# A change to a kernel

A Trainium2 kernel in raw Bass. Each change is traced through the code before it is run; then its result is given, and at the end why.

## The inputs

From the reference program:

~~~python
kernel_name = 'mk_audio_tower_d1_tok_audfeat512_r4_58e2a1'
~~~

The reference program's inputs, by name, type and shape:

~~~text
x: float32 [64, 750, 2]
L0_tok_W: float32 [256, 128]
L0_tok_b: float32 [128]
L0_tok_gamma: float32 [128]
L0_tok_beta: float32 [128]
L0_attn_W_dq: float32 [128, 64]
L0_attn_W_uq: float32 [64, 128]
L0_attn_W_qr: float32 [64, 16]
L0_attn_W_dkv: float32 [128, 85]
L0_attn_W_ukv: float32 [85, 256]
L0_attn_W_kr: float32 [128, 16]
L0_attn_W_o: float32 [128, 128]
L0_attn_q_ln_g: float32 [64]
L0_attn_q_ln_b: float32 [64]
L0_attn_kv_ln_g: float32 [85]
L0_attn_kv_ln_b: float32 [85]
L0_ffn_Wuz: float32 [256, 128]
L0_ffn_buz: float32 [256]
L0_ffn_Wwz: float32 [256, 256]
L0_ffn_bwz: float32 [256]
L0_ffn_Wur: float32 [256, 128]
L0_ffn_bur: float32 [256]
L0_ffn_Wwr: float32 [256, 256]
L0_ffn_bwr: float32 [256]
L0_ffn_Wu: float32 [256, 128]
L0_ffn_bu: float32 [256]
L0_ffn_Ww: float32 [256, 256]
L0_ffn_bw: float32 [256]
L0_ffn_Wo: float32 [128, 256]
L0_ffn_bo: float32 [128]
~~~

## The kernel

This version passes the check below. Parts that the changes do not touch are left out, as marked.

~~~python
from contextlib import ExitStack
import numpy as np
import concourse.bass as bass
from concourse import mybir
F32 = mybir.dt.float32
BF16 = mybir.dt.bfloat16
ALU = mybir.AluOpType
ACT = mybir.ActivationFunctionType
AX_X = mybir.AxisListType.X
B = 64
T = 10
NT = T // 2
D = 128
HEADS, DH, R = 8, 16, 2
HD = DH + R
QR = HEADS * R
DQ, DKV = D // 2, 2 * D // 3
H = 256
KC = H // 128
# ... lines 20 to 23 left out
LAT = 2 * DKV + QR
KVR = DKV + QR
TOKW = 0
# ... lines 27 to 38 stand in the diff
ROWS_KV = 112
WX = 0
WH = WX + 3 * H
WO = WH + 3 * KC * H
PACK_G = WO + KC * D
RG, ZG, CG = range(3)
GROUPS = [[0], [1, 2], [3, 4]]
XF = 2 * len(GROUPS[0]) + 1
KEYS = [[(0, 2)], [(0, 4)], [(0, 3), (3, 6)], [(0, 4), (4, 8)], [(0, 3), (3, 6), (6, 10)]]
# ... lines 48 to 54 stand in the diff
    ("xg_turn", 1), ("r_x", 1), ("c_x", 1), ("r", 2, 0), ("r", 2, 1), ("z_x", 1), ("z", 2), ("c", 2, 0), ("c", 2, 1),
    ("proj", 2), ("h1_turn", 2), ("lat", 2), ("c_turn", 2), ("k", 2), ("q", 2), ("v", 2), ("r", 3, 0), ("r", 3, 1),
# ... lines 57 to 61 left out
    ("c", 7, 1), ("mix", 4), ("h2", 4), ("xg_turn", 4), ("out", 2), ("r_x", 4),
    ("c_x", 4), ("r", 8, 0), ("r", 8, 1), ("z_x", 4), ("z", 8), ("c", 8, 0), ("c", 8, 1), ("out", 3), ("out", 4, 0),
# ... lines 64 to 70 stand in the diff
    ("h1T", 2), ("ckvT", 2), ("cqT", 2), ("k", 2), ("v", 2), ("exp", 2), ("tr", 3, 0), ("tr", 3, 1), ("tz", 3),
    ("tc", 3, 0), ("tc", 3, 1), ("onT", 2), ("xg", 2), ("h2h", 2), ("xgT", 2), ("ot", 0), ("tr", 4, 0), ("tr", 4, 1),
# ... lines 73 to 75 left out
    ("tc", 7, 1), ("exp", 4), ("onT", 4), ("xg", 4), ("h2h", 4), ("xgT", 4), ("ot", 2), ("tr", 8, 0), ("tr", 8, 1),
    ("tz", 8), ("tc", 8, 0), ("tc", 8, 1), ("ot", 3), ("ot", 4, 0), ("tr", 9, 0), ("tr", 9, 1), ("tz", 9),
# ... lines 78 to 90 stand in the diff
    ("reduce", 3, 0), ("prod", 3, 1), ("reduce", 3, 1), ("softmax", 3), ("rh", 5, 0), ("rh", 5, 1), ("keep", 5),
    ("move", 5, 0), ("hs", 5, 0), ("move", 5, 1), ("hs", 5, 1), ("pn", 3), ("stats_gru", 3), ("o", 1), ("rh", 6, 0),
# ... lines 93 to 95 left out
    ("stats_gru", 4), ("o", 2), ("rh", 8, 0), ("rh", 8, 1), ("keep", 8), ("move", 8, 0), ("hs", 8, 0), ("move", 8, 1),
    ("hs", 8, 1), ("o", 3), ("o", 4, 0), ("rh", 9, 0), ("rh", 9, 1), ("keep", 9), ("move", 9, 0), ("hs", 9, 0),
# ... lines 98 to 111 stand in the diff
        def bank(name):
            return ctx.enter_context(nc.psum_tensor(name, [128, 512], F32))
        def sem(name):
            return ctx.enter_context(nc.semaphore(name))
# ... lines 116 to 155 stand in the diff
        prod = sb("prod", [128, NT, T, HEADS, HD])
        sc = sb("sc", [128, NT, T, HEADS])
# ... lines 158 to 168 left out
        xgT = sb("xgT", [128, NT, D])
        stats = sb("stats", [128, NT, 5, 6])
# ... lines 171 to 177 stand in the diff
        move = sb("move", [128, KC, B])
        ot = sb("ot", [128, NT, D])
        o = sb("o", [128, NT, D])
        turn_ps = bank("turn_ps")
        mm_ps = bank("mm_ps")
        y_ps = bank("y_ps")
        r_ps = [bank(f"r{m}_ps") for m in range(KC)]
        z_ps = bank("z_ps")
        c_ps = [bank(f"c{m}_ps") for m in range(KC)]
        s_x_first = sem("s_x_first")
        s_x = sem("s_x")
        s_w_tok = sem("s_w_tok")
        s_wa = sem("s_wa")
# ... lines 191 to 197 stand in the diff
        s_zeros = sem("s_zeros")
        s_warm = sem("s_warm")
        s_ident = sem("s_ident")
        s_centre = sem("s_centre")
# ... lines 202 to 230 stand in the diff
        s_lat = sem("s_lat")
        s_cn = sem("s_cn")
        s_cT_ps = sem("s_cT_ps")
        s_cqT = sem("s_cqT")
# ... lines 235 to 264 left out
        s_tz = sem("s_tz")
        s_tc = sems("s_tc")
# ... lines 267 to 271 left out
        s_ot = sem("s_ot")
        s_o = sem("s_o")
        s_stored = sem("s_stored")
        block = ctx.enter_context(nc.Block())
# ... lines 276 to 286 stand in the diff
            return z_ps[:, m * 2 * B + (t % 2) * B:m * 2 * B + (t % 2 + 1) * B]
        def z_both(t):
            return z_ps[:, 0:4 * B].rearrange("p (m e b) -> p m e b", m=KC, e=2)[:, :, t % 2, :]
# ... lines 290 to 292 left out
        def span(g):
            return GROUPS[g][0], GROUPS[g][-1] + 1
# ... lines 295 to 303 left out
        def _(sp):
            sp.dma_start(x_sb[:, 0:XF * D], x[:, 0:XF * D]).then_inc(s_x_first, 16)
# ... lines 306 to 311 stand in the diff
                    sp.wait_ge(s_o, j + 1 if j < NT - 1 else j + 1 + par)
                    sp.dma_start(out[:, 2 * j + par, :], o[par * B:(par + 1) * B, j, :]).then_inc(s_stored, 16)
            sp.wait_ge(s_stored, 16 * T)
        @block.gpsimd
        def _(pool):
# ... lines 317 to 335 stand in the diff
                    pool.wait_ge(s_mv_tok, b)
                    nc.gpsimd.tensor_scalar(ve[:, a:b, 3], mv[:, a:b, 3, 1], 1.0, EPS_TOK, ALU.mult, ALU.add) \
                        .then_inc(s_ve_tok, 1)
# ... lines 339 to 356 stand in the diff
                    pool.wait_ge(s_eps_h, j + 1)
                    pool.wait_ge(s_mv_lat, 2 * b)
# ... lines 359 to 385 stand in the diff
                    pool.wait_ge(s_pn, j + 1)
                    weights = pn[:, j, lo:hi, :].rearrange("p s h -> p (s h)").unsqueeze(2) \
                        .broadcast_to([128, (hi - lo) * HEADS, DH])
                    nc.gpsimd.tensor_tensor(prod_v[:, j, lo:hi, :, :].rearrange("p s h d -> p (s h) d"),
                                            v[:, lo:hi, :].rearrange("p s (h d) -> p (s h) d", h=HEADS), weights,
                                            ALU.mult).then_inc(s_prod_v, 1)
# ... lines 392 to 398 left out
                if stage == "rstd_gru":
                    pool.wait_ge(s_mv_gru, j + 1)
                    nc.gpsimd.tensor_scalar(ve[:, j, 4:5], mv[:, j, 4, 1:2], 1.0, EPS, ALU.mult, ALU.add) \
                        .then_inc(s_ve_gru, 1)
                    pool.wait_ge(s_ve_gru, j + 1)
                    nc.gpsimd.tensor_tensor(rstd[:, j, 4:5], ve[:, j, 4:5], minus_half[:, 0:1], ALU.pow) \
                        .then_inc(s_rstd_gru, 1)
        @block.scalar
        def _(act):
# ... lines 408 to 417 stand in the diff
                    if j == 0:
                        nc.scalar.copy(xT[:, 0:XF * B], turn_ps[:, 0:XF * B]).then_inc(s_xT, 1)
                    else:
                        nc.scalar.copy(xT[:, XF * B:], c_ps[1][:, 0:(T + 1 - XF) * B]).then_inc(s_xT, 1)
# ... lines 422 to 426 left out
                if stage == "cqT":
# ... lines 428 to 436 stand in the diff
                    act.wait_ge(s_cT_ps, j + 1)
                    act.wait_ge(s_wkv, 16)
                    keys = turn_ps[0:KVR, n * D:2 * n * D].rearrange("p (t b) -> p t b", t=2 * n)
                    nc.scalar.activation(ckvT[:, 2 * a:2 * b, :, :],
                                         keys.unsqueeze(2).broadcast_to([KVR, 2 * n, 2, B]), ACT.Identity,
                                         bias=w_kv[0:KVR, GKV + 1:GKV + 2], scale=w_kv[0:KVR, GKV:GKV + 1]).then_inc(s_ckvT, 1)
                if stage == "prep_q":
                    a, b = TOKENS[j]
# ... lines 445 to 452 stand in the diff
                    act.wait_ge(s_wkv, 16)
                    nc.scalar.copy(dst[:, :, :, 0:DH],
                                   w_kv[0:KVR, 0:D].rearrange("p (h d) -> p h d", h=HEADS).unsqueeze(1)
                                   .broadcast_to([KVR, b - a, HEADS, DH])).then_inc(s_wkt, 1)
# ... lines 457 to 459 left out
                if stage == "k":
                    act.wait_ge(s_k_ps, j + 1)
                    nc.scalar.copy(k[:, 2 * j:2 * j + 2, :].rearrange("p s c -> p (s c)"),
                                   y_ps[:, 0:2 * HEADS * HD]).then_inc(s_k, 1)
                if stage == "v":
                    act.wait_ge(s_v_ps, j + 1)
                    nc.scalar.copy(v[:, 2 * j:2 * j + 2, :].rearrange("p s c -> p (s c)"),
                                   (y_ps if j else c_ps[0])[:, 0:2 * D]).then_inc(s_v, 1)
# ... lines 468 to 474 stand in the diff
                    nc.scalar.activation(p[:, j, 0:S, :], scm[:, j, 0:S, :], ACT.Exp, scale=SCALE).then_inc(s_p, 1)
                if stage == "onT":
                    act.wait_ge(s_onT_ps, j + 1)
                    nc.scalar.copy(onT[:, j, :], turn_ps[:, 0:D]).then_inc(s_onT, 1)
                if stage == "xg":
                    act.wait_ge(s_rstd_gru, j + 1)
# ... lines 481 to 487 left out
                if stage == "xgT":
                    act.wait_ge(s_xgT_ps, j + 1)
                    nc.scalar.activation(xgT[:, j, :], turn_ps[:, 0:D], ACT.Copy, bias=1.0).then_inc(s_xgT, 1)
# ... lines 491 to 507 stand in the diff
                        rows_ = slice(0, 2 * B)
# ... lines 509 to 515 stand in the diff
            def moments(s_stats, s_mv, rows_, done):
                for j, at, src in rows_:
                    nc.vector.bn_stats(stats[:, j, at, :], src).then_inc(s_stats, 1)
                for i, (j, at, src) in enumerate(rows_):
                    dve.wait_ge(s_stats, done + i + 1)
                    nc.vector.bn_aggr(mv[:, j, at, :], stats[:, j, at, :]).then_inc(s_mv, 1)
            def centred(dst, src, total, width):
                return nc.vector.scalar_tensor_tensor(out=dst, in0=total, scalar=-1.0 / width, in1=src, op0=ALU.mult,
                                                      op1=ALU.add)
            for stage, j, *part in DVE_ORDER:
                S = 2 * j + 2
                if stage == "prep_tok":
                    dve.wait_ge(s_w_tok, 16)
                    source = w_a[:, TOKW:TOKW + 2 * D].rearrange("p (e d) -> p e d", e=2)
                    nc.vector.tensor_reduce(tok_sum[:, :], source, AX_X, ALU.add).then_inc(s_prep_sum, 1)
# ... lines 531 to 540 stand in the diff
                        nc.vector.tensor_reduce(lat_sum[:, i:i + 1], c_ps[0][:, lo:lo + width], AX_X, ALU.add) \
                            .then_inc(s_lat_sum, 1)
                    nc.vector.tensor_copy(w_d[:, LKR:LAT], c_ps[0][:, LKR:LAT]).then_inc(s_lat_w, 1)
                    nc.vector.tensor_copy(w_d[:, LQ + DQ:LKV], c_ps[0][:, LQ + DQ:LKV]).then_inc(s_lat_w, 1)
# ... lines 545 to 548 left out
                if stage == "prep_out":
                    source = w_a[:, WOUT:WOUT + D]
                    dve.wait_ge(s_wa, 16)
                    nc.vector.tensor_reduce(out_sum[:, :], source, AX_X, ALU.add).then_inc(s_out_sum, 1)
                    dve.wait_ge(s_out_sum, 1)
                    nc.vector.tensor_scalar(w_o2[:, D:D + 1], out_sum[:, :], 1.0 / D, None, ALU.mult) \
                        .then_inc(s_out_w, 1)
# ... lines 556 to 581 stand in the diff
                    dve.wait_ge(s_lat, j + 1)
                    moments(s_stats_lat, s_mv_lat,
                            [(i, s, y_ps[:, (i - a) * LAT + lo:(i - a) * LAT + lo + width])
                             for i in range(a, b) for s, lo, width in ((0, LQ, DQ), (1, LKV, DKV))], 2 * a)
                if stage == "cn":
                    a, b = span(j)
                    n = b - a
                    dve.wait_ge(s_rstd_lat, j + 1)
                    lat = y_ps[:, 0:n * LAT].rearrange("p (j c) -> p j c", j=n)
                    nc.vector.tensor_tensor(cn[:, a:b, 0:2 * DKV].rearrange("p j (s c) -> p j s c", s=2),
# ... lines 592 to 597 stand in the diff
                if stage == "prod":
                    lo, hi = KEYS[j][part[0]]
# ... lines 600 to 604 left out
                if stage == "reduce":
                    lo, hi = KEYS[j][part[0]]
# ... lines 607 to 680 left out
        def _(pe):
            turn_free, mm_free, y_free = [], [], []
# ... lines 683 to 688 left out
            def halves(dst, weights, moving, start, stop):
                for c in range(2):
                    mm = nc.tensor.matmul(dst[c * 64:(c + 1) * 64, :], weights[:, c * 64:(c + 1) * 64], moving,
# ... lines 692 to 698 left out
            for stage, j, *part in PE_ORDER:
                if stage == "fill":
                    warm_up(j)
                if stage == "x_turn":
                    pe.wait_ge(*((s_x_first, 16) if j == 0 else (s_x, 16)))
                    lo, hi, dst = (0, XF, turn_ps) if j == 0 else (XF, T + 1, c_ps[1])
                    for c in range(lo, hi):
                        mm = nc.tensor.transpose(dst[:, (c - lo) * B:(c - lo + 1) * B], x_sb[:, c * D:(c + 1) * D],
                                                 ident[0:B, 0:B])
# ... lines 708 to 729 stand in the diff
                    nc.tensor.matmul(c_ps[0][:, 0:LAT], centre[:, 0:D], w_a[:, WD:WD + LAT], start=True, stop=True) \
                        .then_inc(s_lat_ps, 1)
# ... lines 732 to 746 stand in the diff
                    turn_free = [(s_h1T, j + 1)]
                if stage == "lat":
# ... lines 749 to 752 left out
                    for i in range(a, b):
                        mm = nc.tensor.matmul(y_ps[:, (i - a) * LAT:(i - a + 1) * LAT], h1T[:, i, :], w_d[:, :],
                                              start=True, stop=True)
                    mm.then_inc(s_lat, 1)
                    y_free = [(s_cn, 2 * (j + 1))]
                if stage == "c_turn":
                    a, b = span(j)
                    n = b - a
# ... lines 761 to 767 stand in the diff
                    turn_free = [(s_cqT, j + 1), (s_ckvT, j + 1)]
                if stage == "q":
                    wait_for(mm_free)
                    pe.wait_ge(s_cqT, group_of(j) + 1)
                    pe.wait_ge(s_rope_w, 1)
                    pe.wait_ge(s_wqt, 2 if j else 1)
                    for par in range(2):
                        rows_ = slice(par * B, (par + 1) * B)
                        mm = nc.tensor.matmul(mm_ps[rows_, 0:HEADS * HD], cqT[:, j, rows_], w_qt[:, 2 * j + par, :],
                                              start=True, stop=True)
                    mm.then_inc(s_q_ps, 1)
                    mm_free = [(s_prod, key_parts(j + 1))]
                if stage == "k":
# ... lines 781 to 783 left out
                    for par in range(2):
                        mm = nc.tensor.matmul(y_ps[:, par * HEADS * HD:(par + 1) * HEADS * HD], both_halves(j, par),
# ... lines 786 to 788 left out
                if stage == "v":
# ... lines 790 to 794 left out
                    for par in range(2):
                        mm = nc.tensor.matmul((y_ps if j else c_ps[0])[:, par * D:(par + 1) * D], both_halves(j, par),
# ... lines 797 to 829 left out
                if stage == "z_x":
# ... lines 831 to 835 left out
                    for m in range(KC):
                        mm = halves(z_ps[:, 2 * m * B:2 * (m + 1) * B], w_x(ZG, m), xgT[:, j, :], m == 0, j == 0)
                    if j == 0:
                        mm.then_inc(s_z_ps, 1)
                if stage == "c_x":
                    pe.wait_ge(s_xgT, j + 1)
                    pe.wait_ge(s_wx, 2)
                    for m in range(KC):
                        if j:
# ... lines 845 to 871 stand in the diff
                        if kc == KC - 1:
                            mm.then_inc(s_c_ps[m], 1)
                if stage == "out":
                    if j < NT - 1:
                        steps, rows_ = slice(2 * j, 2 * j + 2), slice(0, 2 * B)
                        wait_for(mm_free)
                    else:
# ... lines 879 to 886 stand in the diff
                                              w_o(kc), start=False, stop=(kc == KC - 1))
                    mm.then_inc(s_out_ps, 1)
                    mm_free = [(s_ot, j + 1)]
def kernel(**inputs):
# ... lines 891 to 893 left out
    def chunks(w):
        return w.reshape(-1, 128, w.shape[1]).transpose(1, 0, 2).reshape(128, -1)
    f, g = "L0_attn_", "L0_ffn_"
# ... lines 897 to 930 stand in the diff
    out = nc.dram_tensor("out", (B, T, D), F32, kind="ExternalOutput").ap()
# ... lines 932 to 934 left out
~~~

## The check

Each version is built for the chip and then run in the instruction-level simulator with its race detector on. The run must end, and the outputs must be finite and agree with the reference within bounds. A version can fail by a data race, a semaphore race, a deadlock, NaN or inf, wrong values, a read of memory that it has not written, or a refusal by the build. The simulator fills memory that was never written with NaN and refuses most reads of bytes that still belong to an earlier tile.

## Change 1, to the kernel above

~~~diff
--- before.py
+++ after.py
@@ -27,12 +27,14 @@
 WD = TOKW + 2 * D
 WOUT = WD + LAT
 PACK_A = WOUT + D
-WQR = D
-WQS = WQR + QR
-GQ = WQS + QR
-CS = GQ + 2
-PACK_Q = CS + 2 * T * QR
-ROWS_Q = 96
+GQ = D
+PACK_Q = GQ + 2
+RT = DQ
+PACK_R = RT + T * QR
+BO = D
+BG = 2 * D
+GAMMA = BG + 3 * H
+ROWS = GAMMA + 2 * D
 WROT = 2 * D
 GKV = WROT + T * QR
 PACK_KV = GKV + 2
@@ -48,7 +50,7 @@
 VALUES = [[(0, 2)], [(0, 2), (2, 4)], [(0, 3), (3, 6)], [(0, 4), (4, 8)], [(0, 5), (5, 10)]]
 TOKENS = [(0, 2), (2, T)]
 PE_ORDER = [
-    ("x_turn", 0), ("x_turn", 1), ("prep_lat", 0), ("proj", 0), ("h1_turn", 0), ("lat", 0), ("c_turn", 0),
+    ("affine", 0), ("x_turn", 0), ("proj", 0), ("x_turn", 1), ("prep_lat", 0), ("rope", 0), ("h1_turn", 0), ("lat", 0), ("c_turn", 0),
     ("prep_bias", 0), ("prep_bias", 1), ("k", 0), ("q", 0), ("v", 0), ("mix", 0), ("h2", 0), ("xg_turn", 0),
     ("proj", 1), ("h1_turn", 1), ("lat", 1), ("c_turn", 1), ("z_x", 0), ("c_x", 0), ("r_x", 0), ("k", 1), ("q", 1),
     ("v", 1), ("r", 1, 0), ("r", 1, 1), ("z", 1), ("c", 1, 0), ("c", 1, 1), ("mix", 1), ("h2", 1),
@@ -64,7 +66,7 @@
     ("r", 9, 0), ("r", 9, 1), ("z", 9), ("c", 9, 0), ("c", 9, 1), ("out", 4, 1),
 ]
 ACT_ORDER = [
-    ("xT", 0), ("xT", 1), ("prep_q", 0), ("prep_k", 0), ("h1T", 0), ("ckvT", 0), ("cqT", 0), ("k", 0), ("v", 0), ("wx", 0), ("wx", 1), ("prep_q", 1), ("prep_k", 1), ("exp", 0),
+    ("xT", 0), ("shift", 0), ("xT", 1), ("rope", 0), ("prep_q", 0), ("prep_k", 0), ("h1T", 0), ("ckvT", 0), ("cqT", 0), ("k", 0), ("v", 0), ("wx", 0), ("wx", 1), ("prep_q", 1), ("prep_k", 1), ("exp", 0),
     ("onT", 0), ("xg", 0), ("h2h", 0), ("xgT", 0), ("h1T", 1), ("ckvT", 1), ("cqT", 1), ("tz", 0), ("tc", 0, 0),
     ("tc", 0, 1), ("k", 1), ("v", 1), ("tr", 1, 0), ("tr", 1, 1), ("tz", 1), ("tc", 1, 0), ("tc", 1, 1), ("exp", 1),
     ("onT", 1), ("xg", 1), ("h2h", 1), ("xgT", 1), ("tr", 2, 0), ("tr", 2, 1), ("tz", 2), ("tc", 2, 0), ("tc", 2, 1),
@@ -78,13 +80,13 @@
     ("tc", 9, 0), ("tc", 9, 1), ("ot", 4, 1),
 ]
 DVE_ORDER = [
-    ("prep_tok", 0), ("stats_tok", 0), ("prep_lat", 0), ("hg", 0), ("h1", 0), ("stats_h1", 0), ("stats_lat", 0),
+    ("prep_tok", 0), ("prep_gain", 0), ("stats_tok", 0), ("prep_lat", 0), ("h1", 0), ("stats_h1", 0), ("stats_lat", 0),
     ("cn", 0), ("prep_out", 0), ("prod", 0, 0), ("reduce", 0, 0), ("softmax", 0), ("pn", 0), ("weigh", 0),
-    ("stats_gru", 0), ("stats_tok", 1), ("hg", 1), ("stats_h1", 1), ("stats_lat", 1), ("cn", 1), ("move", 0, 0),
+    ("stats_gru", 0), ("stats_tok", 1), ("h1", 1), ("stats_h1", 1), ("stats_lat", 1), ("cn", 1), ("move", 0, 0),
     ("hs", 0, 0), ("move", 0, 1), ("hs", 0, 1), ("prod", 1, 0), ("reduce", 1, 0), ("softmax", 1), ("rh", 1, 0),
     ("rh", 1, 1), ("keep", 1), ("move", 1, 0), ("hs", 1, 0), ("move", 1, 1), ("hs", 1, 1), ("pn", 1),
     ("stats_gru", 1), ("rh", 2, 0), ("rh", 2, 1), ("keep", 2), ("move", 2, 0), ("hs", 2, 0), ("move", 2, 1),
-    ("hs", 2, 1), ("stats_tok", 2), ("hg", 2), ("stats_h1", 2), ("stats_lat", 2), ("cn", 2), ("prod", 2, 0),
+    ("hs", 2, 1), ("stats_tok", 2), ("h1", 2), ("stats_h1", 2), ("stats_lat", 2), ("cn", 2), ("prod", 2, 0),
     ("reduce", 2, 0), ("prod", 2, 1), ("reduce", 2, 1), ("softmax", 2), ("rh", 3, 0), ("rh", 3, 1), ("keep", 3),
     ("move", 3, 0), ("hs", 3, 0), ("move", 3, 1), ("hs", 3, 1), ("pn", 2), ("stats_gru", 2), ("o", 0), ("rh", 4, 0),
     ("rh", 4, 1), ("keep", 4), ("move", 4, 0), ("hs", 4, 0), ("move", 4, 1), ("hs", 4, 1), ("prod", 3, 0),
@@ -98,14 +100,14 @@
     ("move", 9, 1), ("hs", 9, 1), ("o", 4, 1),
 ]
 POOL_ORDER = [
-    ("rstd_tok", 0), ("eps_h", 0), ("rstd_lat", 0), ("prep_rope", 0), ("scale", 0), ("scale", 1), ("scale", 2),
-    ("rstd_gru", 0), ("rstd_tok", 1), ("h1", 1), ("eps_h", 1), ("rstd_lat", 1), ("weigh", 1, 0), ("weigh", 1, 1), ("sum", 1),
-    ("rstd_gru", 1), ("rstd_tok", 2), ("h1", 2), ("eps_h", 2), ("rstd_lat", 2), ("weigh", 2, 0), ("weigh", 2, 1), ("sum", 2),
+    ("rstd_tok", 0), ("rstd_h1", 0), ("rstd_lat", 0),
+    ("rstd_gru", 0), ("rstd_tok", 1), ("rstd_h1", 1), ("rstd_lat", 1), ("weigh", 1, 0), ("weigh", 1, 1), ("sum", 1),
+    ("rstd_gru", 1), ("rstd_tok", 2), ("rstd_h1", 2), ("rstd_lat", 2), ("weigh", 2, 0), ("weigh", 2, 1), ("sum", 2),
     ("rstd_gru", 2), ("weigh", 3, 0), ("weigh", 3, 1), ("sum", 3), ("rstd_gru", 3), ("weigh", 4, 0), ("weigh", 4, 1),
     ("sum", 4), ("rstd_gru", 4),
 ]
 WARM = 5
-def audio_tower(nc, x, pack_a, pack_q, pack_kv, rows, affine, pack_g, out):
+def audio_tower(nc, x, pack_a, pack_q, pack_r, pack_kv, rows, pack_g, out):
     with ExitStack() as ctx:
         def sb(name, shape, dt=F32):
             return ctx.enter_context(nc.sbuf_tensor(name, shape, dt))
@@ -116,40 +118,37 @@
         def sems(name, n=KC):
             return [sem(f"{name}{i}") for i in range(n)]
         w_a = sb("w_a", [128, PACK_A])
-        w_q = sb("w_q", [ROWS_Q, PACK_Q])
+        w_q = sb("w_q", [DQ, PACK_Q])
+        w_r = sb("w_r", [QR, PACK_R])
         w_kv = sb("w_kv", [ROWS_KV, PACK_KV])
-        w_qt = sb("w_qt", [DKV, T, HEADS * HD])
+        w_qt = sb("w_qt", [DQ, T, HEADS * HD])
         w_kt = sb("w_kt", [KVR, T, HEADS * HD])
         w_g = sb("w_g", [128, PACK_G])
-        w_hs = sb("w_hs", [128, 3 * KC * H + KC * D])
         w_xs = sb("w_xs", [128, 3 * H])
-        w_tok = sb("w_tok", [128, 2, D])
+        w_tok = sb("w_tok", [128, 2, 2, D])
         w_d = sb("w_d", [128, LAT])
         w_o2 = sb("w_o2", [128, D + 1])
         ident = sb("ident", [128, D])
         centre = sb("centre", [128, D + 1])
-        rope_cos = sb("rope_cos", [DKV, T, QR])
-        rope_sin = sb("rope_sin", [DKV, T, QR])
-        row_b = sb("row_b", [2, 2 * D + 3 * H])
-        row_c = sb("row_c", [1, D])
-        gamma_b = sb("gamma_b", [128, 2 * D])
+        row_b = sb("row_b", [2, ROWS])
+        row_c = sb("row_c", [1, 2 * D])
         shift_b = sb("shift_b", [128, D])
         tok_sum = sb("tok_sum", [128, 2])
         row_sum = sb("row_sum", [1, 1])
         lat_sum = sb("lat_sum", [128, 2])
         out_sum = sb("out_sum", [128, 1])
         ones = sb("ones", [1, 128])
+        twos = sb("twos", [1, 128])
         mean_row = sb("mean_row", [2, 128])
         minus_half = sb("minus_half", [128, 6])
         zeros = sb("zeros", [128, 512], BF16)
         warm = sb("warm", [128, 1])
         x_sb = sb("x_sb", [B, (T + 1) * D])
         xT = sb("xT", [128, (T + 1) * B])
-        hg = sb("hg", [128, NT, D])
         h1 = sb("h1", [128, NT, D])
         h1T = sb("h1T", [128, NT, D])
         cn = sb("cn", [128, NT, LAT])
-        cqT = sb("cqT", [DKV, NT, D])
+        cqT = sb("cqT", [DQ, NT, D])
         ckvT = sb("ckvT", [KVR, T, 2, B])
         k = sb("k", [128, T, HEADS * HD])
         v = sb("v", [128, T, D])
@@ -171,7 +170,7 @@
         mv = sb("mv", [128, NT, 5, 2])
         ve = sb("ve", [128, NT, 5])
         rstd = sb("rstd", [128, NT, 5])
-        eps_h = sb("eps_h", [128, NT, 1])
+        eps_h = sb("rstd_h1", [128, NT, 1])
         hs = sb("hs", [128, KC, T, B])
         tc = sb("tc", [128, KC, B])
         rh = sb("rh", [128, KC, B])
@@ -191,7 +190,8 @@
         s_wq = sem("s_wq")
         s_wkv = sem("s_wkv")
         s_rows = sem("s_rows")
-        s_gamma = sem("s_gamma")
+        s_wr = sem("s_wr")
+        s_affine = sem("s_affine")
         s_wx_in = sem("s_wx_in")
         s_wh_in = sem("s_wh_in")
         s_const = sem("s_const")
@@ -202,29 +202,28 @@
         s_shift = sem("s_shift")
         s_prep_sum = sem("s_prep_sum")
         s_tok_w = sem("s_tok_w")
+        s_tok_wg = sem("s_tok_wg")
         s_lat_ps = sem("s_lat_ps")
         s_lat_sum = sem("s_lat_sum")
         s_lat_w = sem("s_lat_w")
         s_out_sum = sem("s_out_sum")
         s_out_mean = sem("s_out_mean")
         s_out_w = sem("s_out_w")
-        s_rope_parts = sem("s_rope_parts")
+        s_rope_ps = sem("s_rope_ps")
         s_rope_w = sem("s_rope_w")
         s_wqt = sem("s_wqt")
         s_wkt = sem("s_wkt")
         s_wx_ps = sem("s_wx_ps")
         s_wx = sem("s_wx")
-        s_scaled = sem("s_scaled")
         s_xT_ps = sem("s_xT_ps")
         s_xT = sem("s_xT")
         s_proj = sem("s_proj")
+        s_projg = sem("s_projg")
         s_stats_tok, s_stats_h1, s_stats_lat, s_stats_gru = (sem(f"s_stats_{n}") for n in ("tok", "h1", "lat", "gru"))
         s_mv_tok, s_mv_h1, s_mv_lat, s_mv_gru = (sem(f"s_mv_{n}") for n in ("tok", "h1", "lat", "gru"))
-        s_ve_tok, s_ve_lat, s_ve_gru = (sem(f"s_ve_{n}") for n in ("tok", "lat", "gru"))
-        s_rstd_tok, s_rstd_lat, s_rstd_gru = (sem(f"s_rstd_{n}") for n in ("tok", "lat", "gru"))
+        s_ve_tok, s_ve_h1, s_ve_lat, s_ve_gru = (sem(f"s_ve_{n}") for n in ("tok", "h1", "lat", "gru"))
+        s_rstd_tok, s_rstd_h1, s_rstd_lat, s_rstd_gru = (sem(f"s_rstd_{n}") for n in ("tok", "h1", "lat", "gru"))
         s_eps_h = sem("s_eps_h")
-        s_hg = sem("s_hg")
-        s_h1_first = sem("s_h1_first")
         s_h1 = sem("s_h1")
         s_h1T_ps = sem("s_h1T_ps")
         s_h1T = sem("s_h1T")
@@ -276,11 +275,10 @@
         def w_x(g, m):
             return w_xs[:, g * H + m * 128:g * H + (m + 1) * 128]
         def w_h(g, kc, m):
-            at = (g * KC + kc) * H + m * 128
-            return w_hs[:, at:at + 128]
+            at = WH + (g * KC + kc) * H + m * 128
+            return w_g[:, at:at + 128]
         def w_o(kc):
-            at = 3 * KC * H + kc * D
-            return w_hs[:, at:at + D]
+            return w_g[:, WO + kc * D:WO + (kc + 1) * D]
         def cols(ps, t):
             return ps[:, (t % 2) * B:(t % 2 + 1) * B]
         def z_cols(m, t):
@@ -306,6 +304,8 @@
             sp.dma_start(x_sb[:, XF * D:], x[:, XF * D:(T + 1) * D]).then_inc(s_x, 16)
             sp.dma_start(w_q[:, :], pack_q).then_inc(s_wq, 16)
             sp.dma_start(w_kv[:, :], pack_kv).then_inc(s_wkv, 16)
+            sp.wait_ge(s_wa, 16)
+            sp.dma_start(w_g[:, WX:WH], pack_g[:, WX:WH]).then_inc(s_wx_in, 16)
             sp.dma_start(w_g[:, WH:], pack_g[:, WH:]).then_inc(s_wh_in, 16)
             for j in range(NT):
                 for par in range(2):
@@ -317,19 +317,16 @@
             nc.gpsimd.memset(warm[:, :], 0.0).then_inc(s_warm, 1)
             nc.gpsimd.memset(ident[:, :], 0.0).then_inc(s_const, 1)
             nc.gpsimd.memset(ones[:, :], 1.0).then_inc(s_const, 1)
+            nc.gpsimd.memset(twos[:, :], 2.0).then_inc(s_const, 1)
             nc.gpsimd.memset(minus_half[:, :], -0.5).then_inc(s_const, 1)
             nc.gpsimd.memset(mean_row[:, :], 1.0 / D).then_inc(s_const, 1)
             nc.gpsimd.memset(centre[:, D:D + 1], 1.0 / D).then_inc(s_const, 1)
-            pool.wait_ge(s_const, 5)
+            pool.wait_ge(s_const, 6)
             nc.gpsimd.affine_select(out=ident[:, :], in_=ident[:, :], compare_op=ALU.not_equal, fill=1.0, base=0,
                                     pattern=[[-1, 128]], channel_multiplier=1).then_inc(s_ident, 1)
             pool.wait_ge(s_ident, 1)
             nc.gpsimd.tensor_scalar(centre[:, 0:D], ident[:, :], 1.0, -1.0 / D, ALU.mult, ALU.add) \
                 .then_inc(s_centre, 1)
-            pool.wait_ge(s_gamma, 16)
-            nc.gpsimd.tensor_scalar(shift_b[:, :], gamma_b[:, D:2 * D], 1.0, 0.5, ALU.mult, ALU.add) \
-                .then_inc(s_shift, 1)
-            pool.wait_ge(s_shift, 1)
             for stage, j, *part in POOL_ORDER:
                 if stage == "rstd_tok":
                     a, b = span(j)
@@ -339,18 +336,16 @@
                     pool.wait_ge(s_ve_tok, j + 1)
                     nc.gpsimd.tensor_tensor(rstd[:, a:b, 3], ve[:, a:b, 3], minus_half[:, 0:b - a], ALU.pow) \
                         .then_inc(s_rstd_tok, 1)
-                if stage == "h1":
-                    a, b = span(j)
-                    pool.wait_ge(s_hg, b)
-                    shifts = shift_b[:, :].unsqueeze(1).broadcast_to([128, b - a, D])
-                    nc.gpsimd.tensor_tensor(h1[:, a:b, :], hg[:, a:b, :], shifts, ALU.add).then_inc(s_h1, 1)
-                if stage == "eps_h":
+                if stage == "rstd_h1":
                     a, b = span(j)
                     pool.wait_ge(s_mv_h1, b)
                     nc.gpsimd.tensor_scalar(eps_h[:, a:b, 0], mv[:, a:b, 2, 1], EPS, EPS * EPS, ALU.mult, ALU.add) \
                         .then_inc(s_eps_h, 1)
                     nc.gpsimd.tensor_scalar(ve[:, a:b, 2], mv[:, a:b, 2, 1], 1.0, EPS, ALU.mult, ALU.add) \
-                        .then_inc(s_ve_lat, 1)
+                        .then_inc(s_ve_h1, 1)
+                    pool.wait_ge(s_ve_h1, j + 1)
+                    nc.gpsimd.tensor_tensor(rstd[:, a:b, 2], ve[:, a:b, 2], minus_half[:, 0:b - a], ALU.pow) \
+                        .then_inc(s_rstd_h1, 1)
                 if stage == "rstd_lat":
                     a, b = span(j)
                     n = b - a
@@ -359,27 +354,10 @@
                     nc.gpsimd.tensor_tensor(ve[:, a:b, 0:2], mv[:, a:b, 0:2, 1],
                                             eps_h[:, a:b, :].broadcast_to([128, n, 2]), ALU.add) \
                         .then_inc(s_ve_lat, 1)
-                    pool.wait_ge(s_ve_lat, 2 * (j + 1))
-                    half = minus_half[:, 0:3 * n].rearrange("p (j s) -> p j s", s=3)
-                    nc.gpsimd.tensor_tensor(rstd[:, a:b, 0:3], ve[:, a:b, 0:3], half, ALU.pow) \
+                    pool.wait_ge(s_ve_lat, j + 1)
+                    half = minus_half[:, 0:2 * n].rearrange("p (j s) -> p j s", s=2)
+                    nc.gpsimd.tensor_tensor(rstd[:, a:b, 0:2], ve[:, a:b, 0:2], half, ALU.pow) \
                         .then_inc(s_rstd_lat, 1)
-                if stage == "prep_rope":
-                    pool.wait_ge(s_wq, 16)
-                    for dst, at, i in ((rope_cos, WQR, 0), (rope_sin, WQS, 1)):
-                        weights = w_q[0:DKV, at:at + QR].unsqueeze(1).broadcast_to([DKV, T, QR])
-                        waves = w_q[0:DKV, CS + i * T * QR:CS + (i + 1) * T * QR].rearrange("p (t c) -> p t c", t=T)
-                        nc.gpsimd.tensor_tensor(dst[:, :, :], weights, waves, ALU.mult).then_inc(s_rope_parts, 1)
-                    pool.wait_ge(s_rope_parts, 2)
-                    nc.gpsimd.tensor_tensor(
-                        w_qt[:, :, :].rearrange("p t (h d) -> p (t h) d", h=HEADS)[:, :, DH:HD],
-                        rope_cos[:, :, :].rearrange("p t (h r) -> p (t h) r", h=HEADS),
-                        rope_sin[:, :, :].rearrange("p t (h r) -> p (t h) r", h=HEADS), ALU.add).then_inc(s_rope_w, 1)
-                if stage == "scale":
-                    lo, hi, factor = ((0, 2 * KC * H, 0.5), (2 * KC * H, 3 * KC * H, 0.25),
-                                      (3 * KC * H, 3 * KC * H + KC * D, 0.5))[j]
-                    pool.wait_ge(s_wh_in, 16)
-                    nc.gpsimd.tensor_scalar(w_hs[:, lo:hi], w_g[:, WH + lo:WH + hi], factor, 1.0, ALU.mult,
-                                            ALU.mult).then_inc(s_scaled, 1)
                 if stage == "weigh":
                     lo, hi = VALUES[j][part[0]]
                     pool.wait_ge(s_v, j + 1)
@@ -408,10 +386,9 @@
             act.dma_start(w_a[:, 0:WD], pack_a[:, 0:WD]).then_inc(s_w_tok, 16)
             act.dma_start(row_b[:, :], rows).then_inc(s_rows, 16)
             act.dma_start(w_a[:, WD:], pack_a[:, WD:]).then_inc(s_wa, 16)
-            act.dma_start(gamma_b[:, :], affine.broadcast_to([128, 2 * D])).then_inc(s_gamma, 16)
-            act.dma_start(w_g[:, WX:WH], pack_g[:, WX:WH]).then_inc(s_wx_in, 16)
             act.wait_ge(s_warm, 1)
             nc.scalar.activation(warm[:, :], warm[:, :], ACT.Tanh)
+            act.dma_start(w_r[:, :], pack_r).then_inc(s_wr, 16)
             for stage, j, *part in ACT_ORDER:
                 if stage == "xT":
                     act.wait_ge(s_xT_ps, j + 1)
@@ -428,9 +405,8 @@
                     a, b = span(j)
                     act.wait_ge(s_cT_ps, j + 1)
                     act.wait_ge(s_wq, 16)
-                    nc.scalar.activation(cqT[:, a:b, :].rearrange("p j c -> p (j c)"), turn_ps[0:DKV, 0:(b - a) * D],
-                                         ACT.Identity, bias=w_q[0:DKV, GQ + 1:GQ + 2],
-                                         scale=w_q[0:DKV, GQ:GQ + 1]).then_inc(s_cqT, 1)
+                    nc.scalar.activation(cqT[:, a:b, :].rearrange("p j c -> p (j c)"), turn_ps[0:DQ, 0:(b - a) * D],
+                                         ACT.Identity, bias=w_q[:, GQ + 1:GQ + 2], scale=w_q[:, GQ:GQ + 1]).then_inc(s_cqT, 1)
                 if stage == "ckvT":
                     a, b = span(j)
                     n = b - a
@@ -445,8 +421,16 @@
                     act.wait_ge(s_wq, 16)
                     nc.scalar.copy(
                         w_qt[:, a:b, :].rearrange("p t (h d) -> p t h d", h=HEADS)[:, :, :, 0:DH],
-                        w_q[0:DKV, 0:D].rearrange("p (h d) -> p h d", h=HEADS).unsqueeze(1)
-                        .broadcast_to([DKV, b - a, HEADS, DH])).then_inc(s_wqt, 1)
+                        w_q[:, 0:D].rearrange("p (h d) -> p h d", h=HEADS).unsqueeze(1)
+                        .broadcast_to([DQ, b - a, HEADS, DH])).then_inc(s_wqt, 1)
+                if stage == "rope":
+                    act.wait_ge(s_rope_ps, 1)
+                    nc.scalar.copy(w_qt[:, :, :].rearrange("p t (h d) -> p (t h) d", h=HEADS)[:, :, DH:HD],
+                                   c_ps[1][0:DQ, 0:T * QR].rearrange("p (g r) -> p g r", r=R)).then_inc(s_rope_w, 1)
+                if stage == "shift":
+                    act.wait_ge(s_affine, 1)
+                    act.wait_ge(s_tok_wg, 1)
+                    nc.scalar.activation(shift_b[:, :], r_ps[0][:, D:2 * D], ACT.Copy, bias=0.5).then_inc(s_shift, 1)
                 if stage == "prep_k":
                     a, b = TOKENS[j]
                     dst = w_kt[:, a:b, :].rearrange("p t (h d) -> p t h d", h=HEADS)
@@ -468,7 +452,8 @@
                 if stage == "wx":
                     lo, hi = ((0, 2 * H), (2 * H, 3 * H))[j]
                     act.wait_ge(s_wx_ps, j + 1)
-                    nc.scalar.copy(w_xs[:, lo:hi], (z_ps, r_ps[0])[j][:, 0:hi - lo]).then_inc(s_wx, 1)
+                    nc.scalar.activation(w_xs[:, lo:hi], (z_ps, r_ps[0])[j][:, 0:hi - lo], ACT.Copy,
+                                         scale=(2.0, 4.0)[j]).then_inc(s_wx, 1)
                 if stage == "exp":
                     S = 2 * j + 2
                     act.wait_ge(s_scm, j + 1)
@@ -491,17 +476,17 @@
                 if stage == "tr":
                     m = part[0]
                     act.wait_ge(s_r_ps[m], j)
-                    nc.scalar.activation(cols(r_ps[m], j), cols(r_ps[m], j), ACT.Tanh, scale=0.5) \
+                    nc.scalar.activation(cols(r_ps[m], j), cols(r_ps[m], j), ACT.Tanh, scale=0.25) \
                         .then_inc(s_tr[m], 1)
                 if stage == "tz":
                     act.wait_ge(s_z_ps, j + 1)
-                    nc.scalar.activation(z_both(j), z_both(j), ACT.Tanh, scale=0.5).then_inc(s_tz, 1)
+                    nc.scalar.activation(z_both(j), z_both(j), ACT.Tanh, scale=0.25).then_inc(s_tz, 1)
                 if stage == "tc":
                     m = part[0]
                     act.wait_ge(s_c_ps[m], j + 1)
                     if j:
                         act.wait_ge(s_move[m], j)
-                    nc.scalar.activation(tc[:, m, :], cols(c_ps[m], j), ACT.Tanh).then_inc(s_tc[m], 1)
+                    nc.scalar.activation(tc[:, m, :], cols(c_ps[m], j), ACT.Tanh, scale=0.25).then_inc(s_tc[m], 1)
                 if stage == "ot":
                     if j < NT - 1:
                         act.wait_ge(s_out_ps, j + 1)
@@ -509,7 +494,7 @@
                     else:
                         act.wait_ge(s_out_ps, NT + part[0])
                         rows_ = slice(part[0] * B, (part[0] + 1) * B)
-                    nc.scalar.activation(ot[rows_, j, :], mm_ps[rows_, 0:D], ACT.Tanh, scale=0.5).then_inc(s_ot, 1)
+                    nc.scalar.activation(ot[rows_, j, :], mm_ps[rows_, 0:D], ACT.Tanh, scale=0.25).then_inc(s_ot, 1)
         @block.vector
         def _(dve):
             nc.vector.memset(zeros[:, :], 0.0).then_inc(s_zeros, 1)
@@ -531,10 +516,17 @@
                     dve.wait_ge(s_rows, 16)
                     nc.vector.tensor_reduce(row_sum[:, :], row_b[0:1, 0:D], AX_X, ALU.add).then_inc(s_prep_sum, 1)
                     dve.wait_ge(s_prep_sum, 1)
-                    centred(w_tok[:, :, :], source, tok_sum[:, :].unsqueeze(2).broadcast_to([128, 2, D]), D) \
+                    centred(w_tok[:, :, 0, :], source, tok_sum[:, :].unsqueeze(2).broadcast_to([128, 2, D]), D) \
                         .then_inc(s_tok_w, 1)
                     dve.wait_ge(s_prep_sum, 2)
-                    centred(row_c[:, :], row_b[0:1, 0:D], row_sum[:, :].broadcast_to([1, D]), D).then_inc(s_tok_w, 1)
+                    centred(row_c[:, 0:D], row_b[0:1, 0:D], row_sum[:, :].broadcast_to([1, D]), D).then_inc(s_tok_w, 1)
+                if stage == "prep_gain":
+                    dve.wait_ge(s_tok_w, 2)
+                    dve.wait_ge(s_affine, 1)
+                    nc.vector.tensor_tensor(w_tok[:, :, 1, :], r_ps[0][:, 0:D].unsqueeze(1).broadcast_to([128, 2, D]),
+                                            w_tok[:, :, 0, :], ALU.mult).then_inc(s_tok_wg, 1)
+                    nc.vector.tensor_tensor(row_c[:, D:2 * D], row_c[:, 0:D], row_b[0:1, GAMMA:GAMMA + D], ALU.mult) \
+                        .then_inc(s_tok_wg, 1)
                 if stage == "prep_lat":
                     dve.wait_ge(s_lat_ps, 1)
                     for i, (lo, width) in enumerate(((LQ, DQ), (LKV, DKV))):
@@ -556,26 +548,23 @@
                     centred(w_o2[:, 0:D], source, out_sum[:, :].broadcast_to([128, D]), D).then_inc(s_out_w, 1)
                 if stage == "stats_tok":
                     a, b = span(j)
-                    dve.wait_ge(s_proj, j + 1)
-                    moments(s_stats_tok, s_mv_tok, [(i, 3, mm_ps[:, (i - a) * D:(i - a + 1) * D]) for i in range(a, b)],
-                            a)
-                if stage == "hg":
+                    dve.wait_ge(*((s_projg, j + 1) if j else (s_proj, 1)))
+                    moments(s_stats_tok, s_mv_tok, [(i, 3, mm_ps[:, 2 * (i - a) * D:(2 * (i - a) + 1) * D])
+                                                       for i in range(a, b)], a)
+                if stage == "h1":
                     a, b = span(j)
                     dve.wait_ge(s_rstd_tok, j + 1)
-                    dve.wait_ge(s_gamma, 16)
+                    dve.wait_ge(s_projg, j + 1)
+                    dve.wait_ge(s_shift, 1)
                     for i in range(a, b):
-                        nc.vector.scalar_tensor_tensor(out=hg[:, i, :], in0=mm_ps[:, (i - a) * D:(i - a + 1) * D],
-                                                       scalar=rstd[:, i, 3:4], in1=gamma_b[:, 0:D], op0=ALU.mult,
-                                                       op1=ALU.mult).then_inc(s_hg, 1)
-                if stage == "h1":
-                    a, b = span(j)
-                    dve.wait_ge(s_hg, b)
-                    dve.wait_ge(s_shift, 1)
-                    shifts = shift_b[:, :].unsqueeze(1).broadcast_to([128, b - a, D])
-                    nc.vector.tensor_tensor(h1[:, a:b, :], hg[:, a:b, :], shifts, ALU.add).then_inc(s_h1_first, 1)
+                        at = (2 * (i - a) + 1) * D
+                        nc.vector.scalar_tensor_tensor(out=h1[:, i, :],
+                                                       in0=mm_ps[:, at:at + D] if j else y_ps[:, 0:D],
+                                                       scalar=rstd[:, i, 3:4], in1=shift_b[:, :], op0=ALU.mult,
+                                                       op1=ALU.add).then_inc(s_h1, 1)
                 if stage == "stats_h1":
                     a, b = span(j)
-                    dve.wait_ge(*((s_h1, j) if j else (s_h1_first, 1)))
+                    dve.wait_ge(s_h1, b)
                     moments(s_stats_h1, s_mv_h1, [(i, 2, h1[:, i, :]) for i in range(a, b)], a)
                 if stage == "stats_lat":
                     a, b = span(j)
@@ -592,6 +581,7 @@
                                             lat[:, :, 0:2 * DKV].rearrange("p j (s c) -> p j s c", s=2),
                                             rstd[:, a:b, 0:2].unsqueeze(3).broadcast_to([128, n, 2, DKV]),
                                             ALU.mult).then_inc(s_cn, 1)
+                    dve.wait_ge(s_rstd_h1, j + 1)
                     nc.vector.tensor_tensor(cn[:, a:b, LKR:LAT], lat[:, :, LKR:LAT],
                                             rstd[:, a:b, 2:3].broadcast_to([128, n, QR]), ALU.mult) \
                         .then_inc(s_cn, 1)
@@ -708,22 +698,45 @@
                     mm.then_inc(s_xT_ps, 1)
                     if j == 0:
                         turn_free = [(s_xT, 1)]
+                if stage == "affine":
+                    pe.wait_ge(s_rows, 16)
+                    pe.wait_ge(s_const, 2)
+                    nc.tensor.matmul(r_ps[0][:, 0:2 * D], ones[:, :], row_b[0:1, GAMMA:GAMMA + 2 * D], start=True,
+                                     stop=True).then_inc(s_affine, 1)
                 if stage == "proj":
                     a, b = span(j)
                     wait_for(mm_free)
-                    pe.wait_ge(s_xT, 1 if j == 0 else 2)
-                    pe.wait_ge(s_tok_w, 1)
-                    for i in range(a, b):
-                        dst = mm_ps[:, (i - a) * D:(i - a + 1) * D]
-                        for e in range(2):
-                            at = (2 * i + e) * B
-                            nc.tensor.matmul(dst, xT[:, at:at + 2 * B], w_tok[:, e, :], start=(e == 0), stop=False)
-                        if j == 0:
-                            pe.wait_ge(s_tok_w, 2)
-                            pe.wait_ge(s_const, 5)
-                        mm = nc.tensor.matmul(dst, ones[:, :], row_c[:, :], start=False, stop=True)
-                    mm.then_inc(s_proj, 1)
-                    mm_free = [(s_hg, b)]
+                    pe.wait_ge(s_tok_w, 2)
+                    if j == 0:
+                        for gain, done in ((0, s_proj), (1, s_projg)):
+                            if gain:
+                                pe.wait_ge(s_tok_wg, 2)
+                            dst = (mm_ps, y_ps)[gain][:, 0:D]
+                            nc.tensor.matmul(dst, ones[:, :], row_c[:, gain * D:(gain + 1) * D], start=True, stop=False)
+                            pe.wait_ge(s_xT, 1)
+                            for e in range(2):
+                                mm = nc.tensor.matmul(dst, xT[:, e * B:(e + 2) * B], w_tok[:, e, gain, :], start=False,
+                                                      stop=(e == 1))
+                            mm.then_inc(done, 1)
+                    else:
+                        pe.wait_ge(s_tok_wg, 2)
+                        for i in range(a, b):
+                            dst = mm_ps[:, 2 * (i - a) * D:2 * (i - a + 1) * D]
+                            nc.tensor.matmul(dst, ones[:, :], row_c[:, :], start=True, stop=False)
+                            pe.wait_ge(s_xT, 2)
+                            for e in range(2):
+                                at = (2 * i + e) * B
+                                mm = nc.tensor.matmul(dst, xT[:, at:at + 2 * B],
+                                                      w_tok[:, e, :, :].rearrange("p g d -> p (g d)"), start=False,
+                                                      stop=(e == 1))
+                            if i == b - 1:
+                                mm.then_inc(s_projg, 1)
+                    mm_free = [(s_h1, b), (s_mv_tok, b)]
+                if stage == "rope":
+                    pe.wait_ge(s_wr, 16)
+                    pe.wait_ge(s_xT, 2)
+                    nc.tensor.matmul(c_ps[1][0:DQ, 0:T * QR], w_r[:, 0:DQ], w_r[:, RT:RT + T * QR], start=True,
+                                     stop=True).then_inc(s_rope_ps, 1)
                 if stage == "prep_lat":
                     pe.wait_ge(s_wa, 16)
                     pe.wait_ge(s_centre, 1)
@@ -732,15 +745,18 @@
                 if stage == "prep_bias":
                     pe.wait_ge(s_wx_in, 16)
                     pe.wait_ge(s_rows, 16)
+                    if j == 1:
+                        pe.wait_ge(s_tok_wg, 1)
+                        pe.wait_ge(s_shift, 1)
                     lo, hi = ((0, 2 * H), (2 * H, 3 * H))[j]
                     dst = (z_ps, r_ps[0])[j][:, 0:hi - lo]
                     nc.tensor.matmul(dst, centre[:, 0:D], w_g[:, WX + lo:WX + hi], start=True, stop=False)
-                    nc.tensor.matmul(dst, mean_row[:, :], row_b[:, 2 * D + lo:2 * D + hi], start=False, stop=True) \
+                    nc.tensor.matmul(dst, mean_row[:, :], row_b[:, BG + lo:BG + hi], start=False, stop=True) \
                         .then_inc(s_wx_ps, 1)
                 if stage == "h1_turn":
                     a, b = span(j)
                     wait_for(turn_free)
-                    pe.wait_ge(*((s_h1, j) if j else (s_h1_first, 1)))
+                    pe.wait_ge(s_h1, b)
                     for i in range(a, b):
                         mm = nc.tensor.transpose(turn_ps[:, (i - a) * D:(i - a + 1) * D], h1[:, i, :], ident[:, :])
                     mm.then_inc(s_h1T_ps, 1)
@@ -761,7 +777,7 @@
                     wait_for(turn_free)
                     pe.wait_ge(s_cn, 2 * (j + 1))
                     for i in range(n):
-                        nc.tensor.transpose(turn_ps[0:DKV, i * D:(i + 1) * D], cn[:, a + i, 0:DKV], ident[:, :])
+                        nc.tensor.transpose(turn_ps[0:DQ, i * D:(i + 1) * D], cn[:, a + i, 0:DQ], ident[:, :])
                         mm = nc.tensor.transpose(turn_ps[0:KVR, (n + i) * D:(n + i + 1) * D], cn[:, a + i, DKV:LAT],
                                                  ident[:, :])
                     mm.then_inc(s_cT_ps, 1)
@@ -845,27 +861,30 @@
                             pe.wait_ge(s_tc[m], 2 * j)
                         elif m == 0:
                             pe.wait_ge(s_v, 1)
+                        else:
+                            pe.wait_ge(s_rope_w, 1)
                         mm = halves(c_ps[m][:, 0:2 * B], w_x(CG, m), xgT[:, j, :], True, j == 0)
                         if j == 0:
                             mm.then_inc(s_c_ps[m], 1)
                 if stage == "r":
                     kc = part[0]
-                    pe.wait_ge(s_scaled, 1)
+                    pe.wait_ge(s_wh_in, 16)
                     pe.wait_ge(s_hs[kc], j)
                     for m in range(KC):
                         mm = halves(cols(r_ps[m], j), w_h(RG, kc, m), hs[:, kc, j - 1, :], False, kc == KC - 1)
                         if kc == KC - 1:
                             mm.then_inc(s_r_ps[m], 1)
                 if stage == "z":
-                    pe.wait_ge(s_scaled, 1)
+                    pe.wait_ge(s_wh_in, 16)
                     for kc in range(KC):
                         pe.wait_ge(s_hs[kc], j)
+                    for kc in range(KC):
                         for m in range(KC):
                             mm = halves(z_cols(m, j), w_h(ZG, kc, m), hs[:, kc, j - 1, :], False, kc == KC - 1)
                     mm.then_inc(s_z_ps, 1)
                 if stage == "c":
                     kc = part[0]
-                    pe.wait_ge(s_scaled, 2)
+                    pe.wait_ge(s_wh_in, 16)
                     pe.wait_ge(s_rh[kc], j)
                     for m in range(KC):
                         mm = halves(cols(c_ps[m], j), w_h(CG, kc, m), rh[:, kc, :], False, kc == KC - 1)
@@ -879,8 +898,8 @@
                         steps, rows_ = slice(2 * j + part[0], 2 * j + part[0] + 1), slice(part[0] * B, (part[0] + 1) * B)
                         if part[0] == 0:
                             wait_for(mm_free)
-                    nc.tensor.matmul(mm_ps[rows_, 0:D], ones[:, rows_], row_b[0:1, D:2 * D], start=True, stop=False)
-                    pe.wait_ge(s_scaled, 3)
+                    nc.tensor.matmul(mm_ps[rows_, 0:D], twos[:, rows_], row_b[0:1, BO:BO + D], start=True, stop=False)
+                    pe.wait_ge(s_wh_in, 16)
                     for kc in range(KC):
                         pe.wait_ge(s_hs[kc], steps.stop)
                         mm = nc.tensor.matmul(mm_ps[rows_, 0:D], hs[:, kc, steps, :].rearrange("p s b -> p (s b)"),
@@ -897,34 +916,29 @@
     pad = np.zeros((D, DKV - DQ), np.float32)
     pack_a = np.concatenate([chunks(a["L0_tok_W"]), a[f + "W_dq"], pad, a[f + "W_dkv"], a[f + "W_kr"],
                              a[f + "W_o"].T], 1)
-    w_qr = a[f + "W_qr"].reshape(DQ, HEADS, R)
-    swapped = w_qr[:, :, ::-1].reshape(DQ, QR)
-    pack_q = np.concatenate([a[f + "W_uq"], w_qr.reshape(DQ, QR), swapped, a[f + "q_ln_g"][:, None],
-                             a[f + "q_ln_b"][:, None]], 1)
+    pack_q = np.concatenate([a[f + "W_uq"], a[f + "q_ln_g"][:, None], a[f + "q_ln_b"][:, None]], 1)
     time = np.arange(T, dtype=np.float32)
     cos, sin = np.cos(time), np.sin(time)
     turns = np.zeros((HEADS, R, T, HEADS, R), np.float32)
     for h in range(HEADS):
         turns[h, 0, :, h, 0], turns[h, 0, :, h, 1] = cos, sin
         turns[h, 1, :, h, 0], turns[h, 1, :, h, 1] = -sin, cos
+    turns = turns.reshape(QR, T * QR)
+    pack_r = np.concatenate([a[f + "W_qr"].T, turns], 1)
     pack_kv = np.zeros((ROWS_KV, PACK_KV), np.float32)
     pack_kv[0:DKV, 0:2 * D] = a[f + "W_ukv"]
-    pack_kv[DKV:KVR, WROT:GKV] = turns.reshape(QR, T * QR)
+    pack_kv[DKV:KVR, WROT:GKV] = turns
     pack_kv[0:DKV, GKV] = a[f + "kv_ln_g"]
     pack_kv[DKV:KVR, GKV] = 1.0
     pack_kv[0:DKV, GKV + 1] = a[f + "kv_ln_b"]
-    rows = np.zeros((2, 2 * D + 3 * H), np.float32)
-    rows[0] = np.concatenate([a["L0_tok_b"], a[g + "bo"]] + [a[g + n] for n in ("bur", "buz", "bu")])
-    rows[1, 2 * D:] = np.concatenate([a[g + n] for n in ("bwr", "bwz", "bw")])
-    affine = np.concatenate([a["L0_tok_gamma"], a["L0_tok_beta"]])[None]
+    rows = np.zeros((2, ROWS), np.float32)
+    rows[0] = np.concatenate([a["L0_tok_b"]] + [a[g + n] for n in ("bo", "bur", "buz", "bu")] +
+                             [a["L0_tok_gamma"], a["L0_tok_beta"]])
+    rows[1, BG:GAMMA] = np.concatenate([a[g + n] for n in ("bwr", "bwz", "bw")])
     pack_g = np.concatenate([a[g + n].T for n in ("Wur", "Wuz", "Wu")] +
                             [chunks(a[g + n].T) for n in ("Wwr", "Wwz", "Ww", "Wo")], 1)
-    waves = np.stack([np.repeat(cos[:, None], QR, 1), sin[:, None] * np.tile(np.array([-1, 1], np.float32), HEADS)])
-    waves = np.broadcast_to(waves.astype(np.float32).reshape(1, -1), (DQ, 2 * T * QR))
-    pack_q = np.concatenate([pack_q, waves], 1)
-    pack_q = np.concatenate([pack_q, np.zeros((ROWS_Q - DQ, PACK_Q), np.float32)], 0)
-    arrays = {"x": a["x"].reshape(B, -1), "pack_a": pack_a, "pack_q": pack_q, "pack_kv": pack_kv, "rows": rows,
-              "affine": affine, "pack_g": pack_g}
+    arrays = {"x": a["x"].reshape(B, -1), "pack_a": pack_a, "pack_q": pack_q, "pack_r": pack_r, "pack_kv": pack_kv,
+              "rows": rows, "pack_g": pack_g}
     arrays = {n: np.ascontiguousarray(w) for n, w in arrays.items()}
     nc = bacc.Bacc("TRN2", target_bir_lowering=False, num_devices=1)
     args = [nc.dram_tensor(n, w.shape, mybir.dt.from_np(w.dtype), kind="ExternalInput").ap() for n, w in arrays.items()]
~~~

### Trace

1. The diff, in order.
   - Constants: `PACK_Q` = 130, `RT` = 64, `PACK_R` = 64 + 160 = 224; `rows` becomes [2, `ROWS`] with `BO`, `BG`, `GAMMA`.
   - Orders: PE gains `affine` and `rope`, and `proj 0` moves before `x_turn 1`. ACT gains `shift` and `rope`. DVE gains `prep_gain`, and `h1` replaces `hg`. Pool loses `prep_rope`, `scale`, `h1`; `eps_h` becomes `rstd_h1`.
   - Buffers: `w_r`, `twos` added; `w_tok` gets a gain axis, `row_c` doubles; `w_hs`, `hg`, `gamma_b`, rope buffers go; `w_qt`, `cqT` shrink to 64 rows.
   - Semaphores: `s_wr`, `s_affine`, `s_tok_wg`, `s_rope_ps`, `s_projg`, `s_ve_h1`, `s_rstd_h1` added; `s_scaled`, `s_hg`, `s_h1_first`, `s_gamma`, `s_rope_parts` removed.
   - SP loads `w_g[:, WX:WH]` after `s_wa`; Pool's `s_const` wait becomes 6.
   - Pool: `s_ve_lat` now counts one per group; `rstd` columns 0:2 and 2 are computed apart.
   - ACT: new `rope` and `shift`; scales 0.25; `wx` copies scaled 2.0 and 4.0.
   - DVE: `stats_tok` strides 2D, `h1` reads `mm_ps` or `y_ps`, `cn` gets an extra wait.
   - PE: new `affine`, `rope`, `proj`; guards on `prep_bias` and `c_x`; weights read from `w_g`; `twos` bias. Host packing follows.

2. `affine`: `pe.wait_ge(s_const, 2)`. Pool increments are ident memset (1), `ones` (2), `twos` (3), up to 6, all from one queue. Could another memset supply the 2? They are all Pool memsets in order, and the strict FIFO per Q7 means each core has done `ones` before later ones; completion 2 therefore names `ones`. K=1, M=128, N=256 lands in `r_ps[0][:, 0:256]`, one bank.

3. Which accesses touch `r_ps[0]` next? DVE `prep_gain` waits `s_affine` 1 and reads columns 0:128, then increments `s_tok_wg` to 1. ACT `shift` waits `s_affine` and `s_tok_wg` 1 before reading 128:256. The Trainium skill's page on PSUM counts even read against read in one bank and quadrant as a collision; the `s_tok_wg` wait keeps these apart. The next PE write there is `prep_bias 1`, guarded by `s_tok_wg` 1 and `s_shift` 1. `prep_bias 0` uses `z_ps`.

4. `prep_gain` operands: `r_ps[0][:, 0:D]` broadcast to [128,2,128], `w_tok[:, :, 0, :]` of the same shape, output slot 1. One PSUM input, legal. `dve.wait_ge(s_tok_w, 2)` covers both centred results. `row_c[:, D:2D]` takes `row_c[:, 0:D]` and `row_b[0:1, GAMMA:GAMMA+D]`, both at partition 0, with `s_rows` already awaited in `prep_tok`. Host row 0 is D + D + 3H + 2D, so GAMMA = 1024 holds gamma and 1152 beta.

5. `proj 0`: `s_tok_w` 2, bias matmul start into `mm_ps[:, 0:128]`, then `s_xT` 1, two matmuls, `s_proj` = 1. Gain 1: `s_tok_wg` 2, same into `y_ps[:, 0:128]`, `s_projg` = 1. `xT` columns reach 192, exactly the three chunks from `x_turn 0`. Does anything circular arise? DVE reaches `prep_gain` with only DMAs and `affine`, which is ahead of `proj` on PE; ACT's `xT 0` precedes `shift`. No cycle.

6. `proj 1`: a=1, b=3. i=1 writes `mm_ps[:, 0:256]`, i=2 writes 256:512. N=256 from `w_tok[:, e, :, :]`, contiguous. The second `start=True` clears the bank's bits, but i=1's group has already issued all three matmuls, so no sum is lost. `s_projg` becomes 2 at i=2; `proj 2` (3,5) makes it 3. DVE waits j+1 each time.

7. `h1`: j=0 reads `y_ps[:, 0:D]`, one increment, `s_h1` = 1; j=1 reads columns 128 and 384, `s_h1` = 3; j=2 gives 5. Users wait `s_h1, b` = 1, 3, 5. Math: gained centred product times rstd plus beta + 0.5, equal to the former `hg` plus shift.

8. Is `y_ps` free when `lat 0` overwrites it? `h1_turn` waits `s_h1` 1, and `h1T` follows it. The `lat` wait on `s_h1T` is in lines left out, but `lat` reads `h1T`. Even without it, PE itself has waited `s_h1` 1 in `h1_turn`, just before `lat` in queue order, so the DVE read is complete. `mm_ps`: `q 0` waits `s_h1` 1 and `s_mv_tok` 1; the aggregate follows its own stats wait, so the stats read is finished as well.

9. `c_ps[1]`: `x_turn 1` fills 512 columns, `xT 1` copies, `rope` waits `s_xT` 2. Product [16,64] by [16,160] gives [64,160]. ACT copy sees 80 groups of 2 against `w_qt` [64, 80, 2]. `q` waits `s_rope_w`; `c_x` 0 with m=1 waits `s_rope_w` 1 before overwriting. Values: component 0 = w0·cos − w1·sin, component 1 = w0·sin + w1·cos, identical to the old swapped form.

10. Removed waits. `proj` used to wait `s_const` 5, which covered `mean_row` and centre. Now `prep_lat` waits `s_centre` 1, and Pool increments that only after `s_const` 6, so `mean_row`, `twos` and `ones` are all ordered before `prep_bias` and `out`. `ident` for `x_turn 0`: no printed wait in the stage, which was first in the old order too; any guard therefore sits in lines left out ahead of the loop, and `affine` does not displace it.

11. Pool. `rstd_h1` j=0: `s_mv_h1` 1, `eps_h`, `ve[...,2]`, wait `s_ve_h1` 1, pow. `rstd_lat`: `s_eps_h` 1, `s_mv_lat` 2, wait `s_ve_lat` 1; counts j+1 match one increment. `minus_half` width 2n ≤ 4 of 6. `cn` waits `s_rstd_lat` and, before `rstd[..., 2:3]`, `s_rstd_h1`. The tensor named "rstd_h1" has no namesake shown.

12. Scales. Gates: 0.25(2x + W·hs) = 0.5(x + 0.5W·hs). Candidate: 0.25(4x + W·rh) = x + 0.25W·rh. Output: 0.25(2bo + Wo·hs) = 0.5(bo + 0.5Wo·hs). `wx 0` covers r and z with 2.0, `wx 1` covers c with 4.0. The j=0 step also goes through 0.25. All agree with the old factors.

13. Weights. `w_h` at WH + (g·KC + kc)·H, `w_o` at WO, consistent with `pack_g`. Readers wait `s_wh_in` 16, a single DMA. `WX:WH` has its own `s_wx_in`; the SP wait on `s_wa` depends only on an ACT-issued DMA.

14. Query path. `cn[..., 0:64]` transposes to `turn_ps[0:64]`; `cqT` reads rows 0:64; bias and scale are `w_q` columns 129 and 128 of 130. `q` contracts 64 rows on both operands. The dropped 21 rows were zero padding. Argument order in `arrays` matches `audio_tower` up to `out`.

15. Weighing. No open fault. The riskiest new access is `r_ps[0]` shared by PE, DVE and ACT, closed by `act.wait_ge(s_tok_wg, 1)` and the two waits in `prep_bias`. The residual risk is an unseen line that uses `s_h1` with its former counting. The forecast is a pass.

Verdict before the run: it passes the check (chance of passing: 84 in 100).

### Result

The version passed the check.

## Why change 1 passed

A near version failed with a data race:

~~~text
PsumBankConflict: PSUM bank conflict (core 0): Activation READ(r0_ps) and the earlier DVE READ(r0_ps) both use PSUM bank 3, partitions 0-31, and nothing orders them: the earlier instruction is DVE instruction #6 and engine Activation is only synchronized with DVE instructions through #1.
Prior Instruction I-462 : DVE TensorTensor wait:S[s_affine]>=1 out=[dt.float32@w_tok_set+128:[[512, 128], [256, 2], [1, 128]]] in=[dt.float32@r0_ps_set:[[512, 128], [0, 2], [1, 128]], dt.float32@w_tok_set:[[512, 128], [256, 2], [1, 128]]] op=AluOpType.mult  update:S[s_tok_wg]++1
[cut]
~~~

From that version to this one:

~~~diff
--- before.py
+++ after.py
@@ -430,4 +430,5 @@
                 if stage == "shift":
                     act.wait_ge(s_affine, 1)
+                    act.wait_ge(s_tok_wg, 1)
                     nc.scalar.activation(shift_b[:, :], r_ps[0][:, D:2 * D], ACT.Copy, bias=0.5).then_inc(s_shift, 1)
                 if stage == "prep_k":
@@ -558,5 +559,6 @@
                     for i in range(a, b):
                         at = (2 * (i - a) + 1) * D
-                        nc.vector.scalar_tensor_tensor(out=h1[:, i, :], in0=mm_ps[:, at:at + D],
+                        nc.vector.scalar_tensor_tensor(out=h1[:, i, :],
+                                                       in0=mm_ps[:, at:at + D] if j else y_ps[:, 0:D],
                                                        scalar=rstd[:, i, 3:4], in1=shift_b[:, :], op0=ALU.mult,
                                                        op1=ALU.add).then_inc(s_h1, 1)
@@ -710,5 +712,5 @@
                             if gain:
                                 pe.wait_ge(s_tok_wg, 2)
-                            dst = mm_ps[:, gain * D:(gain + 1) * D]
+                            dst = (mm_ps, y_ps)[gain][:, 0:D]
                             nc.tensor.matmul(dst, ones[:, :], row_c[:, gain * D:(gain + 1) * D], start=True, stop=False)
                             pe.wait_ge(s_xT, 1)
~~~

The easiest place to break is bank `r_ps[0]`. `prep_gain` reads `r_ps[0][:, 0:D]` on DVE, while `shift` reads `r_ps[0][:, D:2 * D]` on ACT. The columns are disjoint, but the bank and quadrants are the same. `s_affine` orders each reader only after the PE write. `act.wait_ge(s_tok_wg, 1)` puts the ACT read after the DVE read, since the DVE `TensorTensor` that reads the bank makes the first increment.

The near version lacks that wait. Its message names exactly this pair: Activation READ against DVE instruction #6, I-462, with `update:S[s_tok_wg]++1`. The rule, that two engines' reads of one bank and quadrant need ordering, comes from the message. The Trainium skill's PSUM page agrees and counts reads against reads.

The other two hunks send the gain-1 group of `proj 0` to `y_ps`. With `mm_ps[:, gain * D:(gain + 1) * D]`, PE would write `mm_ps` once `s_tok_wg` is 2, while DVE `stats_tok 0`, released by `s_proj`, could read the same bank. That is likely a second conflict; the printed message does not name it, and it was not run in isolation.

`prep_bias 1` overwrites `r_ps[0]` only after `s_tok_wg` 1 and `s_shift` 1. The simulator pass settles nothing about the chip.

The trace in hindsight. The forecast was right. Step 3 decided it: it found the DVE and ACT reads in one bank, applied the read-against-read rule, and closed it with the wait that the near version lacks. Step 5 placed the gain-1 group in `y_ps` but never asked why, so the `mm_ps` overlap with `stats_tok 0` was not examined; the present version does not have it. Step 8 leaned partly on a left-out wait in `lat`, then closed the reuse of `y_ps` from `h1_turn`. Step 10 left the `ident` guard to unprinted lines, and step 15 left unseen uses of `s_h1`. The pass settles those two doubts for the simulator only.

To carry over. When a change makes two engines read different columns of one PSUM bank, or lets one engine write while another reads that bank, find the wait that orders those two engines with each other; a shared wait on the producer is not enough.
